# A change to a kernel

A Trainium2 kernel in raw Bass. Each change is traced through the code before it is run; then its result is given, and at the end why.

## The inputs

From the reference program:

~~~python
kernel_name = 'mk_vit_tower_postln_d2_tok_img1024_r4_203a34'
~~~

The reference program's inputs, by name, type and shape:

~~~text
x: float32 [4, 1, 512, 256]
L0_tok_w_qkv: float32 [768, 256]
L0_tok_b_qkv: float32 [768]
L0_tok_w_out: float32 [256, 256]
L0_tok_b_out: float32 [256]
L0_attn_wq: float32 [256, 256]
L0_attn_wk: float32 [256, 256]
L0_attn_wv: float32 [256, 256]
L0_attn_wg: float32 [256, 256]
L0_attn_wo: float32 [256, 256]
L0_ffn_router_weight: float32 [8, 256]
L0_ffn_router_bias: float32 [8]
L0_ffn_gate_up_proj: float32 [8, 256, 1024]
L0_ffn_gate_up_bias: float32 [8, 1024]
L0_ffn_down_proj: float32 [8, 512, 256]
L0_ffn_down_bias: float32 [8, 256]
L1_attn_Wq: float32 [256, 272]
L1_attn_bq: float32 [272]
L1_attn_Wk: float32 [256, 256]
L1_attn_bk: float32 [256]
L1_attn_Wv: float32 [256, 256]
L1_attn_bv: float32 [256]
L1_attn_Wo: float32 [256, 256]
L1_attn_bo: float32 [256]
L1_attn_qn_w: float32 [16]
L1_attn_kn_w: float32 [16]
L1_ffn_gate_w: float32 [8, 256]
L1_ffn_expert_bias: float32 [8]
L1_ffn_w_up: float32 [8, 352, 256]
L1_ffn_w_down: float32 [8, 256, 352]
L1_ffn_shared_w_up: float32 [352, 256]
L1_ffn_shared_w_down: float32 [256, 352]
~~~

## The kernel

This version passes the check below. Parts that the changes do not touch are left out, as marked.

~~~python
from contextlib import ExitStack
import numpy as np
import concourse.bass as bass
from concourse import mybir
F32 = mybir.dt.float32
BF16 = mybir.dt.bfloat16
I32 = mybir.dt.int32
U32 = mybir.dt.uint32
ALU = mybir.AluOpType
ACT = mybir.ActivationFunctionType
AX_X = mybir.AxisListType.X
P = 128
B = 4
S = 512
D = 256
H = 16
HD = D // H
KD = D // P
TT = S // P
NT = B * TT
# ... lines 21 to 29 left out
NU = (2 * B * S + E * (P - 1)) // P
# ... lines 31 to 37 left out
class Chain:
    def __init__(self, eng, sem):
        self.eng, self.sem, self.n = eng, sem, 0
    def mark(self, ins):
        ins.then_inc(self.sem, 1)
        self.n += 1
        return self.n
    def wait(self, n=None):
        self.eng.wait_ge(self.sem, self.n if n is None else n)
def semaphores(nc, ctx, prefix):
    taken = []
    def sem(name):
        taken.append(nc.alloc_semaphore(prefix + name))
        return taken[-1]
# ... lines 52 to 58 left out
def attention_order(kind):
# ... lines 60 to 65 left out
    else:
        prepare = [(t, "combine", t) for t in range(TT)] + [(4, "deviation_in", 0)]
        prepare += [(5 + t // 2, "normalise_in", t) for t in range(TT)] + [(7, "fetch", t) for t in range(TT)]
        prepare += [(7, "turn_h", 0), (7, "turn_h", 1)] + [(8 + t, "rows", t) for t in range(TT)]
        prepare += [(9 + t, "square", t) for t in range(TT)] + [(12, "root", 0)]
# ... lines 71 to 89 left out
    for u in range(-lead, B * H):
# ... lines 91 to 93 left out
        if softmax and u + lead < B * H:
# ... lines 95 to 107 left out
        fill += [(what, bb, i) for bb in range(ahead, B) for at, what, i in prepare if at == u - H * (bb - ahead)]
# ... lines 109 to 115 left out
    items += [("values", B - 1, TT * (HG - 1) + i) for i in range(TT)]
    items += [(what, B - 2, i) for at, what, i in finish if at >= H]
    items += [(what, B - 1, i) for _, what, i in finish]
    return items
def attention_weights(nc, kind, ctx, dram, sem):
# ... lines 121 to 126 left out
    w["first"] = [room("w_in", [P, KD, nw], dram[f"{kind}_w_in"].rearrange("(k p) n -> p k n", p=P))]
    w["rest"] = [room("w_o", [P, KD, D], dram[f"{kind}_w_o"].rearrange("(k p) n -> p k n", p=P))]
    if kind == "tok":
        w["first"].append(room("bias_qk", [P, 4], dram["tok_b_qk"]))
        w["rest"].append(room("bias_v", [P, D], dram["tok_b_v"].partition_broadcast(P)))
    if kind == "rms":
        w["first"] += [room("bias_in", [P, nw], dram["rms_b_in"].partition_broadcast(P)),
                       room("norm_w", [P, 2], dram["rms_norm_w"])]
    if kind == "ret":
        w["first"] += [room(x, [P, TT, 32 * 8], dram[x].rearrange("(t p) r -> p t r", p=P)) for x in ("cos", "sin")]
# ... lines 137 to 146 left out
def attention(nc, kind, env, dram):
    tok, ret, rmsn = kind == "tok", kind == "ret", kind == "rms"
    softmax = not ret
    htok, ident = env["htok"], env["ident"]
# ... lines 151 to 165 left out
    with ExitStack() as ctx:
        def sb(name, shape, dt=F32):
            return ctx.enter_context(nc.sbuf_tensor(f"{kind}_{name}", shape, dt))
        def ps(name, shape, dt=F32):
            return ctx.enter_context(nc.psum_tensor(f"{kind}_{name}", shape, dt))
        sem = semaphores(nc, ctx, f"{kind}_")
# ... lines 172 to 194 left out
        if not tok:
# ... lines 196 to 202 left out
            mv = sb("mv", [P, NT, 2])
            rstd = sb("rstd", [P, NT])
# ... lines 205 to 220 left out
        first_in = w["first_in"], 16 * len(w["first"])
        rest_in = w["rest_in"], 16 * len(w["rest"])
        x_in = [sem(f"x_in{i}") for i in range(2)]
        fetched = [sem(f"fetched{t}") for t in range(TT)] if rmsn else []
# ... lines 225 to 263 left out
        stats_ready = sem("stats_ready")
        normed = sem("normed")
# ... lines 266 to 290 left out
        def _(sp):
# ... lines 292 to 318 left out
            if ours:
                load_weights(sp, w, "first")
# ... lines 321 to 326 left out
            assert len(spare) <= B * H
            begun = set()
            late = []
            for what, b, i in order:
# ... lines 331 to 334 left out
                if what == "values_in" and tok and i == TT - 1 and b + 2 < B:
# ... lines 336 to 356 left out
        def _(pool):
# ... lines 358 to 364 left out
            for what, b, i in order:
                n = nth[what, b, i]
                if what == "fetch" and b + 1 < B:
                    if b >= 0:
                        pool.wait_ge(combined, TT * b + i + 1)
                    for k in range(2):
# ... lines 371 to 373 left out
                        ).then_inc(fetched[i], 16)
                if what == "deviation_in":
# ... lines 376 to 378 left out
                    chain.mark(pool.tensor_scalar(rstd_in[:, :], mv_in[:, :, 1], 1.0, LN_EPS, ALU.mult, ALU.add))
                    chain.wait()
                    pool.tensor_tensor(rstd_in[:, :], rstd_in[:, :], half[:, 0:TT], ALU.pow).then_inc(rstd_in_ready, 1)
                if what == "rows" and ret:
# ... lines 383 to 387 left out
                    chain.mark(pool.tensor_tensor(r[:, :, 0, :], a[:, :, 0, :], z[:, :, 1, :], ALU.subtract))
                    pool.tensor_tensor(r[:, :, 1, :], a[:, :, 1, :], z[:, :, 0, :], ALU.add).then_inc(rot_ready, 1)
                    chain.wait()
                    pool.wait_ge(rot_ready, n + 1)
                if what == "split":
                    pool.wait_ge(part1_ready, n + 1)
                    pool.tensor_tensor(parts[:, n % 2, 2, :], left[:, n % 2, :], parts[:, n % 2, 1, :],
                                       ALU.subtract).then_inc(parts_ready, 1)
                if what == "turn_max":
# ... lines 397 to 400 left out
                    chain.mark(pool.tensor_copy(mparts[:, 0, :], a))
                    chain.wait()
                    chain.mark(pool.tensor_tensor(r, a, mparts[:, 0, :], ALU.subtract))
                    chain.wait()
                    chain.mark(pool.tensor_copy(mparts[:, 1, :], r))
                    chain.wait()
                    pool.tensor_tensor(mparts[:, 2, :], r, mparts[:, 1, :], ALU.subtract).then_inc(mparts_ready, 1)
# ... lines 408 to 412 left out
                if what == "add_bias":
                    y = htok[:, TT * b + 2 * i:TT * b + 2 * i + 2, :]
# ... lines 415 to 419 left out
                if what == "deviation":
                    t = TT * b
                    pool.wait_ge(stats_ready, t + TT)
                    chain.mark(pool.tensor_scalar(rstd[:, t:t + TT], mv[:, t:t + TT, 1], 1.0, LN_EPS,
                                                  ALU.mult, ALU.add))
                    chain.wait()
                    pool.tensor_tensor(rstd[:, t:t + TT], rstd[:, t:t + TT], half[:, 0:TT],
                                       ALU.pow).then_inc(rstd_ready, 1)
        @block.tensor
        def _(pe):
# ... lines 430 to 440 left out
            def turn_h(b, k):
# ... lines 442 to 444 left out
                for t in range(TT):
                    mm = pe.transpose(dst[:, P * t:P * t + P], htok[:, TT * b + t, P * k:P * k + P], ident[:, :])
# ... lines 447 to 568 left out
            def turn_r(b, k):
                if k == 0:
                    pe.wait_ge(normed, TT * (b + 1))
                dst = use_out("turn_r", b, k)
                for t in range(TT):
                    mm = pe.transpose(dst[:, P * t:P * t + P], htok[:, TT * b + t, P * k:P * k + P], ident[:, :])
# ... lines 575 to 589 left out
        def _(act):
            act.wait_ge(*first_in)
            for what, b, i in order:
# ... lines 593 to 605 left out
                if what == "root":
# ... lines 607 to 610 left out
                    act.activation(rms[:, 0, :, :].rearrange("p t a -> p (t a)"),
                                   ssq[:, :, :].rearrange("p t a -> p (t a)"), ACT.Sqrt,
# ... lines 613 to 670 left out
        def _(dve):
# ... lines 672 to 674 left out
            for what, b, i in order:
                n = nth[what, b, i]
                if what == "combine":
                    dve.wait_ge(fetched[i], 16 * 2 * (b + 1))
                    y = htok[:, TT * b + i, :]
                    for k in range(2):
                        chain.mark(dve.scalar_tensor_tensor(out=y, in0=got[:, i, k, :],
                                                            scalar=back["weight"][:, TT * b + i, k:k + 1], in1=y,
                                                            op0=ALU.mult, op1=ALU.add))
                        chain.wait()
                    chain.mark(dve.bn_stats(stats[:, :], y))
                    chain.wait()
                    dve.bn_aggr(mv_in[:, i, :], stats[:, :]).then_inc(combined, 1)
                    dve.wait_ge(combined, n + 1)
                if what == "normalise_in":
                    dve.wait_ge(rstd_in_ready, b + 1)
                    y = htok[:, TT * b + i, :]
                    dve.tensor_scalar(y, y, mv_in[:, i, 0:1], rstd_in[:, i:i + 1], ALU.subtract,
                                      ALU.mult).then_inc(rows_in, 1)
                if what == "values_in" and n == 0:
                    dve.wait_ge(*rest_in)
                if what == "rows":
# ... lines 697 to 702 left out
                    else:
# ... lines 704 to 707 left out
                        dve.tensor_tensor(quad(xcos[:, :]), quad(src), both(cos[:, i, :]), ALU.mult)
                        dve.tensor_tensor(quad(xsin[:, :]), quad(src), both(sin[:, i, :]),
                                          ALU.mult).then_inc(rows_ready, 1)
# ... lines 711 to 716 left out
                if what == "norm":
                    if i == 0:
                        dve.wait_ge(roots_ready, b + 1)
                    chain.mark(dve.reciprocal(rms[:, 1, i, :], rms[:, 0, i, :]))
                    chain.wait()
                    r = spread(rms[:, 1, i, :].rearrange("p (a o) -> p a o", o=1), [P, 32, HD])
                    dve.tensor_tensor(heads(rot[:, i, :]), heads(rot[:, i, :]), r, ALU.mult).then_inc(rot_ready, 1)
                if what == "qk":
# ... lines 725 to 729 left out
                    if tok:
                        dve.scalar_tensor_tensor(out=left[:, n % 2, :], in0=src, scalar=bias_qk[:, i:i + 1], in1=part0,
                                                 op0=ALU.add, op1=ALU.subtract).then_inc(left_ready, 1)
                    elif rmsn:
                        dve.scalar_tensor_tensor(out=left[:, n % 2, :], in0=src, scalar=norm_w[:, i // 2:i // 2 + 1],
                                                 in1=part0, op0=ALU.mult, op1=ALU.subtract).then_inc(left_ready, 1)
                    else:
                        dve.tensor_tensor(left[:, n % 2, :], src, part0, ALU.subtract).then_inc(left_ready, 1)
# ... lines 738 to 744 left out
                if what == "turn_max":
# ... lines 746 to 749 left out
                    dve.tensor_scalar(negm[:, 0, :], src[0:H * TT // 2, 0:P], -1.0, None, ALU.mult).then_inc(negm_ready, 1)
# ... lines 751 to 762 left out
                if what == "scores" and ret and i % 2 == 0:
# ... lines 764 to 768 left out
                    dve.tensor_tensor(prob[:, hh % P_SLOTS, 0:S].rearrange("p (t n) -> p t n", n=P),
                                      score[:, 0, 0, :].rearrange("p (t n) -> p t n", n=P),
                                      spread(causal[:, :].rearrange("p (t n) -> p t n", t=1), [P, TT, P]),
                                      ALU.mult).then_inc(prob_diag, 1)
                if what == "turn_o":
# ... lines 774 to 777 left out
                    if ret:
                        dve.wait_ge(gate_ready, n + 1)
                        dve.tensor_tensor(heads(otok[:, i, :]), o[:, :, 0:HD], heads(gate[:, b % 2, i, :]),
                                          ALU.mult).then_inc(otok_ready, 1)
                        continue
                    r = rden[:, i, :]
                    if rmsn:
                        dve.wait_ge(gate_ready, n + 1)
                        chain.mark(dve.tensor_tensor(r, o[:, :, HD], gate[:, b % 2, i, :], ALU.mult))
                        chain.wait()
                        dve.reciprocal(r, r).then_inc(rden_step, 1)
                    else:
                        dve.reciprocal(r, o[:, :, HD]).then_inc(rden_step, 1)
                    dve.wait_ge(rden_step, n + 1)
                    dve.tensor_tensor(heads(otok[:, i, :]), o[:, :, 0:HD],
                                      spread(r.rearrange("p (h o) -> p h o", o=1), [P, H, HD]),
                                      ALU.mult).then_inc(otok_ready, 1)
                if what == "project_o":
                    dve.wait_ge(out_filled, out_at[what, b, i] + 1)
                    t = TT * b + 2 * i
                    y = htok[:, t:t + 2, :]
# ... lines 799 to 806 left out
                if what == "stats":
                    dve.wait_ge(y_ready, 2 * b + i // 2 + 1)
                    chain.mark(dve.bn_stats(stats[:, :], htok[:, TT * b + i, :]))
                    chain.wait()
                    dve.bn_aggr(mv[:, TT * b + i, :], stats[:, :]).then_inc(stats_ready, 1)
                    dve.wait_ge(stats_ready, n + 1)
                if what == "layernorm":
                    t = TT * b + i
                    dve.wait_ge(rstd_ready, b + 1)
                    dve.tensor_scalar(htok[:, t, :], htok[:, t, :], mv[:, t, 0:1], rstd[:, t:t + 1],
                                      ALU.subtract, ALU.mult).then_inc(normed, 1)
# ... lines 818 to 821 left out
def moe(nc, layer, env, dram):
    first = layer == 0
    htok, ident = env["htok"], env["ident"]
    rows_in, rows_out = dram[f"slots{layer}"], dram[f"results{layer}"]
    XT = F32 if first else BF16
    with ExitStack() as outer:
        def sbo(name, shape, dt=F32):
            return outer.enter_context(nc.sbuf_tensor(f"m{layer}_{name}", shape, dt))
# ... lines 830 to 832 left out
        if first:
# ... lines 834 to 841 left out
        with ExitStack() as ctx:
            def sb(name, shape, dt=F32):
                return ctx.enter_context(nc.sbuf_tensor(f"r{layer}_{name}", shape, dt))
            def ps(name, shape, dt=F32):
                return ctx.enter_context(nc.psum_tensor(f"r{layer}_{name}", shape, dt))
# ... lines 847 to 854 left out
            choice = sb("choice", [P, NT, E]) if not first else score
# ... lines 856 to 875 left out
            places = ps("places", [P, S])
            counts = ps("counts", [P, S])[:, 0:E]
            sofar = sb("sofar", [P, 2, NT, E])
            if first:
# ... lines 880 to 923 left out
            def _(sp):
                if first:
                    for dst, src in biases:
                        sp.dma_start(dst, src).then_inc(biases_in, 16)
                for dst, src in late:
                    sp.dma_start(dst, src).then_inc(weights_in, 16)
                if not first:
                    for i in range(2 * E):
                        e, up = i // 2, i % 2 == 0
                        if i >= 2:
                            sp.wait_ge(cast_done, i - 1)
                        n = KD * HIDP if up else HC * D
                        src = dram["m1_w_up" if up else "m1_w_dn"][e].rearrange("(k p) n -> p k n", p=P)
                        sp.dma_start(raw[:, i % 2, 0:n].rearrange("p (k n) -> p k n", k=KD if up else HC),
                                     src).then_inc(raw_in[i % 2], 16)
                else:
                    for dst, src in down:
                        sp.dma_start(dst, src).then_inc(down_in, 16)
                    sp.wait_ge(weights_in, 16 * len(late))
            @block.tensor
            def _(pe):
                def turn(b):
                    for k in range(KD):
                        u = KD * b + k
                        if u >= 2:
                            pe.wait_ge(ht_ready, u - 1)
                        for t in range(TT):
                            mm = pe.transpose(turned[:, u % 2, P * t:P * t + P], htok[:, TT * b + t, P * k:P * k + P],
                                              ident[:, :])
                        mm.then_inc(turned_filled, 1)
                def shared_up(b):
                    pe.wait_ge(ht_ready, KD * (b + 1))
                    if b == 0:
                        pe.wait_ge(weights_in, 16 * len(late))
                    for c in range(HC):
                        u = HC * b + c
                        if u >= 2:
                            pe.wait_ge(relu_ready, u - 1)
                        for k in range(KD):
                            mm = pe.matmul(shup[:, u % 2, :], s_up[:, k, P * c:P * c + P],
                                           hT[:, k, S * b:S * b + S], start=(k == 0), stop=(k == KD - 1))
                        mm.then_inc(up_filled, 1)
                def shared_down(b):
                    pe.wait_ge(hid_ready, HC * (b + 1))
                    for i in range(2):
                        u = 2 * b + i
                        if u >= 2:
                            pe.wait_ge(dn_read, u - 1)
                        for t in range(2):
                            for c in range(HC):
                                mm = pe.matmul(shdn[:, u % 2, D * t:D * t + D],
                                               hid[:, b % 2, c, P * (2 * i + t):P * (2 * i + t) + P],
                                               s_dn[:, c, :], start=(c == 0), stop=(c == HC - 1))
# ... lines 977 to 983 stand in the diff
                pe.wait_ge(ones_set, 1)
                flat = lambda a: a.rearrange("p n e -> p (n e)")
                pe.matmul(places[:, 0:NT * E], before[:, :], flat(both[:, :, :]), start=True, stop=False)
                pe.wait_ge(sofar_ready, 1)
# ... lines 988 to 993 stand in the diff
                        if n >= 2:
                            pe.wait_ge(bcast_read, n - 1)
                        pe.matmul(bcast[:, n % 2, 0:width], spread(ident[0:E, e:e + 1], [E, P]),
                                  brows[:, at:at + width], start=True, stop=True).then_inc(bcast_filled, 1)
                if not first:
                    for b in range(B):
                        if b + 1 < B:
                            shared_up(b + 1)
                        if b + 2 < B:
                            turn(b + 2)
                        shared_down(b)
            @block.scalar
            def _(act):
                if first:
                    act.wait_ge(logits_ready, 1)
                act.activation(score[:, :, :].rearrange("p n e -> p (n e)"),
                               logit[:, :, :].rearrange("p n e -> p (n e)"),
                               ACT.Exp if first else ACT.Sigmoid).then_inc(exp_ready, 1)
                if first:
                    for n, (e, at, width) in enumerate(spans):
                        dst = b_gu[:, e, at:at + width] if at < 2 * FI else b_dn[:, e, :]
                        act.wait_ge(bcast_filled, n + 1)
                        act.activation(dst, bcast[:, n % 2, 0:width], ACT.Copy).then_inc(bcast_read, 1)
                if not first:
                    def take(u):
                        act.wait_ge(turned_filled, u + 1)
                        b, k = u // KD, u % KD
                        act.activation(hT[:, k, S * b:S * b + S], turned[:, u % 2, :], ACT.Copy).then_inc(ht_ready, 1)
                    def cast(i):
                        e, up = i // 2, i % 2 == 0
                        n = KD * HIDP if up else HC * D
                        act.wait_ge(raw_in[i % 2], 16 * (i // 2 + 1))
                        dst = (w_up if up else w_dn)[:, e, :, :].rearrange("p k n -> p (k n)")
                        act.activation(dst, raw[:, i % 2, 0:n], ACT.Copy).then_inc(cast_done, 1)
                    def relu(b):
                        for c in range(HC):
                            act.wait_ge(up_filled, HC * b + c + 1)
                            if b >= 2 and c == 0:
# ... lines 1032 to 1044 stand in the diff
            def _(pool):
                pool.memset(ones[:, :], 1.0).then_inc(ones_set, 1)
                pool.wait_ge(slots_ready, 1)
                pool.wait_ge(*env["slots_cleared"][layer])
                for n in range(NT):
                    if not first:
                        pool.wait_ge(scaled_ready, n + 1)
                    for k in range(2):
                        src = htok[:, n, :] if first else scaled[:, n, k, :]
                        pool.indirect_dma_start(rows_in, bass.IndirectOffsetOnAxis(ap=slot[:, n, k:k + 1], axis=0),
                                                src, None).then_inc(sent, 16)
                pool.wait_ge(sent, 16 * 2 * NT)
            @block.vector
            def _(dve):
                chain = Chain(dve, dve_step)
                def then(ins):
                    chain.mark(ins)
                    chain.wait()
                def over_tiles(ap):
                    return spread(ap.rearrange("p (n e) -> p n e", n=1), [P, NT, E])
                def over_experts(ap, n=NT):
                    return spread(ap.rearrange("p (n e) -> p n e", e=1), [P, n, E])
                dve.wait_ge(*env["tables_in"])
                if first:
                    then(dve.tensor_tensor(logit[:, :, :], logit[:, :, :], over_tiles(rb[:, :]), ALU.add))
                    then(dve.tensor_reduce(top[:, :], logit[:, :, :], AX_X, ALU.max))
                    dve.tensor_tensor(logit[:, :, :], logit[:, :, :], over_experts(top[:, :]),
                                      ALU.subtract).then_inc(logits_ready, 1)
                    dve.wait_ge(exp_ready, 1)
                    then(dve.tensor_reduce(total[:, :], score[:, :, :], AX_X, ALU.add))
                    then(dve.reciprocal(total[:, :], total[:, :]))
                    then(dve.tensor_tensor(score[:, :, :], score[:, :, :], over_experts(total[:, :]), ALU.mult))
                else:
                    dve.wait_ge(exp_ready, 1)
                    then(dve.tensor_tensor(choice[:, :, :], score[:, :, :], over_tiles(rb[:, :]), ALU.add))
                for n in range(NT):
                    chain.mark(dve.max(max8[:, n, :], choice[:, n, :]))
                chain.wait()
                for n in range(NT):
                    chain.mark(dve.max_index(idx8[:, n, :], max8[:, n, :], choice[:, n, :]))
                chain.wait()
                for k in range(2):
                    chain.mark(dve.tensor_copy(idxf[:, k, :], idx8[:, :, k]))
                chain.wait()
                for k in range(2):
                    chain.mark(dve.tensor_tensor(pick[:, k, :, :], over_tiles(iota[:, 0:E]),
                                                 over_experts(idxf[:, k, :]), ALU.is_equal))
                chain.wait()
                dve.tensor_tensor(both[:, :, :], pick[:, 0, :, :], pick[:, 1, :, :], ALU.add).then_inc(both_ready, 1)
                dve.wait_ge(both_ready, 1)
                dve.memset(sofar[:, 0, 0:1, :], 0.0)
                then(dve.tensor_copy(sofar[:, 0, 1:NT, :], both[:, 0:NT - 1, :]))
                step, at = 1, 0
                while step < NT:
# ... lines 1099 to 1103 left out
                for k in range(2):
                    chain.mark(dve.tensor_tensor(prod[:, k, :, :], pick[:, k, :, :], score[:, :, :], ALU.mult))
                chain.wait()
                for k in range(2):
                    chain.mark(dve.tensor_reduce(weight[:, :, k], prod[:, k, :, :], AX_X, ALU.add))
                chain.wait()
# ... lines 1110 to 1113 left out
                then(dve.tensor_tensor(tri[:, :, :], upto[:, :, :],
                                       spread(tiles[:, :].rearrange("p (a b) -> p a b", a=1), [P, E, E]), ALU.mult))
                then(dve.tensor_reduce(upto_e[:, :], tri[:, :, :], AX_X, ALU.add))
                then(dve.tensor_tensor(base[:, :], upto_e[:, :], tiles[:, :], ALU.subtract))
                then(dve.tensor_scalar(base[:, :], base[:, :], float(P), None, ALU.mult))
                then(dve.tensor_tensor(place[:, :, :], places[:, 0:NT * E].rearrange("p (n e) -> p n e", e=E),
                                       over_tiles(base[:, :]), ALU.add))
                for k in range(2):
                    chain.mark(dve.tensor_tensor(prod[:, k, :, :], pick[:, k, :, :], place[:, :, :], ALU.mult))
                chain.wait()
                for k in range(2):
                    chain.mark(dve.tensor_reduce(slotf[:, k, :], prod[:, k, :, :], AX_X, ALU.add))
                chain.wait()
                dve.tensor_copy(slot[:, :, :].rearrange("p n k -> p k n"), slotf[:, :, :]).then_inc(slots_ready, 1)
                if not first:
                    def square(b):
                        for u in range(HC * b, HC * b + HC):
                            dve.wait_ge(relu_ready, u + 1)
                            x = hid[:, b % 2, u % HC, :]
                            dve.tensor_tensor(x, x, x, ALU.mult).then_inc(hid_ready, 1)
                    def scale(n):
                        dve.tensor_scalar(scaled[:, n, 0, :], htok[:, n, :], weight[:, n, 0:1], None, ALU.mult)
                        dve.tensor_scalar(scaled[:, n, 1, :], htok[:, n, :], weight[:, n, 1:2], None,
                                          ALU.mult).then_inc(scaled_ready, 1)
                    def join(u):
                        dve.wait_ge(dn_filled, u + 1)
                        y = htok[:, 2 * u:2 * u + 2, :]
                        dve.tensor_tensor(y, y, shdn[:, u % 2, :].rearrange("p (i d) -> p i d", d=D),
                                          ALU.add).then_inc(dn_read, 1)
                    for n in range(TT):
                        scale(n)
                    square(0)
                then(dve.tensor_tensor(cmp[:, :, :],
                                       spread(upto_e[:, :].rearrange("p (n e) -> p n e", n=1), [P, NI, E]),
                                       over_experts(iota[:, :], NI), ALU.is_le))
                then(dve.tensor_reduce(expf[:, :], cmp[:, :, :], AX_X, ALU.add))
                then(dve.tensor_scalar(expf[:, :], expf[:, :], float(E - 1), None, ALU.min))
                then(dve.tensor_copy(expert[:, :], expf[:, :]))
                if not first:
                    def every4(k):
                        return expf[:, k // 4 * 4:NI - 4 + k // 4 * 4].rearrange("p (i o) -> p i o", o=4)[:, :, k % 4]
                    then(dve.tensor_copy(packf[:, 0, :], every4(0)))
                    for k in range(1, 6):
                        dst = packf[:, k % 2, :] if k < 5 else packed[:, :]
                        then(dve.scalar_tensor_tensor(out=dst, in0=every4(k), scalar=float(E ** k),
                                                      in1=packf[:, 1 - k % 2, :], op0=ALU.mult, op1=ALU.add))
                if not first:
                    for b in range(B):
                        if b + 1 < B:
                            square(b + 1)
                            for n in range(TT * (b + 1), TT * (b + 2)):
                                scale(n)
                        dve.wait_ge(scaled_ready, TT * (b + 1))
                        dve.wait_ge(turned_filled, KD * (b + 1))
                        join(2 * b)
                        join(2 * b + 1)
        with ExitStack() as ctx:
            def sb(name, shape, dt=F32):
                return ctx.enter_context(nc.sbuf_tensor(f"t{layer}_{name}", shape, dt))
            def ps(name, shape, dt=F32):
                return ctx.enter_context(nc.psum_tensor(f"t{layer}_{name}", shape, dt))
            sem = semaphores(nc, ctx, f"t{layer}_")
            (tiles_first if first else tiles_second)(nc, env, sb, ps, sem, ctx, dict(
                rows_in=rows_in, rows_out=rows_out, expert=expert, packed=packed, w_dn=w_dn,
                **(dict(w_gu=w_gu, b_gu=b_gu, b_dn=b_dn, down_in=(down_in, 16 * E)) if first else dict(w_up=w_up))))
        if first:
            return
        with ExitStack() as ctx:
            def sb(name, shape, dt=F32):
                return ctx.enter_context(nc.sbuf_tensor(f"c{layer}_{name}", shape, dt))
            sem = semaphores(nc, ctx, f"c{layer}_")
            got = sb("got", [P, NT, 2, D], BF16)
            stats = sb("stats", [P, 6])
            mv = sb("mv", [P, NT, 2])
# ... lines 1188 to 1195 stand in the diff
            root_ready = sem("root_ready")
            normed = sem("normed")
            stored = sem("stored")
            block = ctx.enter_context(nc.Block())
            @block.gpsimd
            def _(pool):
                pool.memset(eps[:, :], LN_EPS).then_inc(eps_set, 1)
                for n in range(NT):
# ... lines 1204 to 1230 stand in the diff
                        chain.wait()
                    chain.mark(dve.bn_stats(stats[:, :], y))
# ... lines 1233 to 1240 stand in the diff
                for n in range(0, NT, 2):
                    sp.wait_ge(normed, n + 2)
                    sp.dma_start(out[:, n:n + 2, :], htok[:, n:n + 2, :]).then_inc(stored, 16)
                sp.wait_ge(stored, 16 * (NT // 2))
def in_steps(eng, first, last, step, unroll=2):
    turns = (last - first) // unroll
    if turns > 1:
        with eng.Fori(0, turns) as i:
            for d in range(unroll):
                step(i * unroll + (first + d), (first + d) % unroll)
    else:
        turns = 0
    for j in range(first + unroll * turns, last):
        step(j, j % unroll)
def tiles_first(nc, env, sb, ps, sem, ctx, t):
    ident, expert = env["ident"], t["expert"]
    KF = FI // P
    xin = sb("xin", [P, 2, D])
    xT = sb("xT", [P, 2, KD, P])
    g = sb("g", [P, 2, FI])
    u = sb("u", [P, 2, FI])
    sig = sb("sig", [P, 2, FI])
    act_t = sb("act", [P, 2, FI])
    aT = sb("aT", [P, 2, KF, P])
    y = sb("y", [P, 2, D])
    x_ps = ps("x_ps", [P, 2 * KD, P])
    g_ps = ps("g_ps", [P, 2, FI])
    u_ps = ps("u_ps", [P, 2, FI])
    a_ps = ps("a_ps", [P, KF, P])
    y_ps = ps("y_ps", [P, 2 * D])
    x_in = [sem(f"x_in{i}") for i in range(2)]
    x_turned = sem("x_turned")
    xT_ready = sem("xT_ready")
    g_filled = sem("g_filled")
    u_filled = sem("u_filled")
    g_ready = sem("g_ready")
    u_ready = sem("u_ready")
    g_min = sem("g_min")
    u_clip = sem("u_clip")
    sig_ready = sem("sig_ready")
    glu_ready = sem("glu_ready")
    a_ready = sem("a_ready")
    a_turned = sem("a_turned")
    aT_ready = sem("aT_ready")
    y_filled = sem("y_filled")
    y_ready = sem("y_ready")
    y_saved = [sem(f"y_saved{i}") for i in range(2)]
    block = ctx.enter_context(nc.Block())
    def of_expert(eng, j):
        return eng.value_load(expert[0:1, bass.ds(j, 1)], min_val=0, max_val=E - 1)
    @block.sync
    def _(sp):
        def rows(ap, j):
# ... lines 1294 to 1305 left out
    def _(pe):
        def turn_x(j, q, early=False):
            pe.wait_ge(x_in[q], 8 * (j - q) + 16)
            if not early:
# ... lines 1310 to 1313 left out
        def gate(j, q, early=False):
            e = of_expert(pe, j)
            pe.wait_ge(xT_ready, j + 1)
            if not early:
# ... lines 1318 to 1324 left out
        def up(j, q, e, early=False):
            if not early:
# ... lines 1327 to 1332 left out
        def turn_a(j, q, early=False):
            pe.wait_ge(a_ready, j + 1)
            if not early:
# ... lines 1336 to 1339 left out
        def down(j, q, early=False):
            e = of_expert(pe, j)
            pe.wait_ge(aT_ready, j + 1)
            if not early:
# ... lines 1344 to 1371 left out
        last = NU - 2
        e = gate(last + 1, 1 - last % 2)
        down(last - 2, last % 2)
        up(last + 1, 1 - last % 2, e)
        turn_a(last - 1, 1 - last % 2)
        down(last - 1, 1 - last % 2)
        turn_a(last, last % 2)
        down(last, last % 2)
        turn_a(last + 1, 1 - last % 2)
        down(last + 1, 1 - last % 2)
    @block.scalar
    def _(act):
# ... lines 1384 to 1410 left out
        last = NU - 1
        take_a(last - 2, last % 2)
        sigmoid(last, last % 2)
        save(last - 4, last % 2)
        take_a(last - 1, 1 - last % 2)
        save(last - 3, 1 - last % 2)
        take_a(last, last % 2)
        for j in range(last - 2, NU):
            save(j, j % 2)
    @block.gpsimd
    def _(pool):
        def step(j, q):
            pool.wait_ge(sig_ready, j + 1)
            pool.tensor_tensor(sig[:, q, :], sig[:, q, :], g[:, q, :], ALU.mult).then_inc(glu_ready, 1)
        in_steps(pool, 0, NU, step)
    @block.vector
    def _(dve):
        def hidden(j, q, early=False):
# ... lines 1429 to 1443 left out
            if not early:
                dve.wait_ge(a_turned, j - 1)
            dve.scalar_tensor_tensor(out=act_t[:, q, :], in0=u[:, q, :], scalar=1.0, in1=sig[:, q, :],
                                     op0=ALU.add, op1=ALU.mult).then_inc(a_ready, 1)
        def result(j, q, early=False):
            e = of_expert(dve, j)
            dve.wait_ge(y_filled, j + 1)
            if not early:
# ... lines 1452 to 1467 left out
def tiles_second(nc, env, sb, ps, sem, ctx, t):
    packed, ident = t["packed"], env["ident_bf"]
    HC = HIDP // P
    DEEP = 4
    xin = sb("xin", [P, DEEP, D], BF16)
# ... lines 1473 to 1475 left out
    y = sb("y", [P, DEEP, D], BF16)
    x_ps = [ps(f"x_ps{i}", [P, 2 * S], BF16) for i in range(2)]
    h_ps = [ps(f"h_ps{i}", [P, 512]) for i in range(2)]
    y_ps = [ps(f"y_ps{i}", [P, 512]) for i in range(2)]
    x_in = [sem(f"x_in{i}") for i in range(DEEP)]
    x_turned = sem("x_turned")
    xT_ready = sem("xT_ready")
    h_filled = sem("h_filled")
    h_ready = sem("h_ready")
    hsq_ready = sem("hsq_ready")
    y_filled = sem("y_filled")
    y_ready = sem("y_ready")
    y_saved = [sem(f"y_saved{i}") for i in range(DEEP)]
    block = ctx.enter_context(nc.Block())
    @block.sync
    def _(sp):
        def rows(ap, j):
            return ap[bass.ds(j * P, P), :]
        def load(j, q):
            sp.dma_start(xin[:, q, :], rows(t["rows_in"], j)).then_inc(x_in[q], 16)
        def step(j, q):
            sp.wait_ge(x_turned, j - DEEP + 1)
            load(j, q)
        for j in range(DEEP):
            load(j, j)
        in_steps(sp, DEEP, NU, step, DEEP)
        for q, s in enumerate(y_saved):
            sp.wait_ge(s, 16 * len(range(q, NU, DEEP)))
    @block.tensor
    def _(pe):
        def turn_x(j, q, early=False):
            pe.wait_ge(x_in[q], 16 // DEEP * (j - q) + 16)
            if not early:
                pe.wait_ge(xT_ready, j - 1)
            for k in range(KD):
                mm = pe.transpose(x_ps[q % 2][:, P * k:P * k + P], xin[:, q, P * k:P * k + P], ident[:, :])
            mm.then_inc(x_turned, 1)
        def of_experts(i):
            word = pe.value_load(packed[0:1, bass.ds(i, 1)], min_val=0, max_val=E ** 6 - 1)
            return [(word // E ** k) % E for k in range(6)]
        def up(j, q, e, early=False):
            pe.wait_ge(xT_ready, j + 1)
            if not early:
                pe.wait_ge(h_ready, j - 1)
            for c in range(HC):
                for k in range(KD):
                    mm = pe.matmul(h_ps[q % 2][:, P * c:P * c + P],
                                   t["w_up"][:, bass.ds(e, 1), k, P * c:P * c + P].rearrange("p o n -> p (o n)"),
                                   xT[:, q % 2, k, :], start=(k == 0), stop=(k == KD - 1))
            mm.then_inc(h_filled, 1)
        def down(j, q, e, early=False):
            pe.wait_ge(hsq_ready, j + 1)
            if not early:
                pe.wait_ge(y_ready, j - 1)
            for c in range(HC):
                mm = pe.matmul(y_ps[q % 2][:, 0:D], hsq[:, q % 2, c, :],
# ... lines 1532 to 1540 stand in the diff
                down(j - 1, d, e[d], early and d < 2)
        turn_x(0, 0, True)
        turn_x(1, 1, True)
        e = of_experts(0)
# ... lines 1545 to 1554 stand in the diff
            if j + 2 < NU:
                turn_x(j + 2, (j + 2) % DEEP)
            if j + 1 < NU:
                up(j + 1, (j + 1) % DEEP, e[j + 1 - done])
            down(j - 1, (j - 1) % DEEP, e[j - 1 - done])
    @block.scalar
    def _(act):
        def take_x(j, q):
            act.wait_ge(x_turned, j + 1)
            act.activation(xT[:, q % 2, :, :], x_ps[q % 2][:, 0:D].rearrange("p (k n) -> p k n", k=KD), ACT.Copy).then_inc(xT_ready, 1)
        def relu(j, q, early=False):
            act.wait_ge(h_filled, j + 1)
            if not early:
                act.wait_ge(hsq_ready, j - 1)
            act.activation(h[:, q % 2, :, :].rearrange("p c n -> p (c n)"), h_ps[q % 2][:, 0:HIDP],
                           ACT.Relu).then_inc(h_ready, 1)
        def save(j, q):
            act.wait_ge(y_ready, j + 1)
            act.dma_start(t["rows_out"][bass.ds(j * P, P), :], y[:, q, :]).then_inc(y_saved[q], 16)
        def step(j, q):
            take_x(j, q)
            relu(j - 1, (q - 1) % DEEP)
            save(j - 4, q)
        take_x(0, 0)
        take_x(1, 1)
        relu(0, 0, True)
        take_x(2, 2)
        relu(1, 1, True)
        take_x(3, 3)
        relu(2, 2)
        in_steps(act, 4, NU, step, DEEP)
        relu(NU - 1, (NU - 1) % DEEP)
        for j in range(NU - 4, NU):
            save(j, j % DEEP)
    @block.vector
    def _(dve):
        def square(j, q, early=False):
            dve.wait_ge(h_ready, j + 1)
            if not early:
                dve.wait_ge(y_filled, j - 1)
            x = h[:, q % 2, :, :]
            dve.tensor_tensor(hsq[:, q % 2, :, :], x, x, ALU.mult).then_inc(hsq_ready, 1)
        def result(j, q, early=False):
            dve.wait_ge(y_filled, j + 1)
            if not early:
                dve.wait_ge(y_saved[q], 16 // DEEP * (j - q))
            dve.tensor_copy(y[:, q, :], y_ps[q % 2][:, 0:D]).then_inc(y_ready, 1)
        def step(j, q):
            square(j, q)
            result(j - 2, (q - 2) % DEEP)
        for j in range(DEEP + 2):
            square(j, j % DEEP, j < 2)
            if j >= 2:
                result(j - 2, j - 2, True)
        in_steps(dve, DEEP + 2, NU, step, DEEP)
        for j in (NU - 2, NU - 1):
            result(j, j % DEEP)
# ... lines 1612 to 1619 left out
def vit_tower(nc, dram):
    with ExitStack() as ctx:
        htok = ctx.enter_context(nc.sbuf_tensor("htok", [P, NT, D], F32))
        ident = ctx.enter_context(nc.sbuf_tensor("ident", [P, P], F32))
# ... lines 1624 to 1637 left out
        tables_in = ctx.enter_context(nc.semaphore("tables_in"))
# ... lines 1639 to 1641 left out
        env = dict(htok=htok, logits=logits, ident=ident, ident_bf=ident_bf, tables_in=(tables_in, 16 * len(loads)),
                   slots_cleared=[(s, 16 * n) for s, n in zip(cleared, clears)], slot=slot, weight=weight,
                   experts_rows=dict(rows=dram["results0"], slot=slot, weight=weight), **tables)
        with ExitStack() as early:
            zeros = early.enter_context(nc.sbuf_tensor("zeros", [P, ZCOLS], F32))
            env["ret_weights"] = attention_weights(
                nc, "ret", early, dram, lambda name: ctx.enter_context(nc.semaphore(f"ret_{name}")))
            later = [(dst, src, tables_in) for dst, src in loads]
            w = env["ret_weights"]
            later += [(dst, src, w[f"{which}_in"]) for which in ("first", "rest") for dst, src in w[which]]
            for layer, zero in enumerate((zeros[:, :], zeros[:, :].bitcast(BF16))):
                flat = dram[f"slots{layer}"].rearrange("(p r) d -> p (r d)", p=P)
                per = ZCOLS * (layer + 1)
                later += [(flat[:, c * per:(c + 1) * per], zero, cleared[layer]) for c in range(clears[layer])]
            env["tok_spare"] = later
# ... lines 1657 to 1670 left out
def kernel(**inputs):
# ... lines 1672 to 1683 left out
    arrays = {
        "x": I["x"].reshape(B * S, D).T,
# ... lines 1686 to 1719 left out
    dram = {k[3:]: nc.dram_tensor(k, a.shape, _mybir.dt.from_np(a.dtype), kind="ExternalInput").ap()
            for k, a in arrays.items()}
    dram["out"] = nc.dram_tensor("out_0", (B * S, D), F32, kind="ExternalOutput").ap()
    dram["scratch"] = nc.dram_tensor("scratch", (B, 2, SK, H, S), BF16, kind="Internal").ap()
    for layer, dt in ((0, F32), (1, BF16)):
        dram[f"slots{layer}"] = nc.dram_tensor(f"slots{layer}", (NS * P, D), dt, kind="Internal").ap()
        dram[f"results{layer}"] = nc.dram_tensor(f"results{layer}", (NU * P, D), dt, kind="Internal").ap()
    vit_tower(nc, dram)
    r = _run(nc, [arrays], core_ids=[0])
    return r.results[0]["out_0"].reshape(B, S, D)
~~~

## The check

Each version is built for the chip and then run in the instruction-level simulator with its race detector on. The run must end, and the outputs must be finite and agree with the reference within bounds. A version can fail by a data race, a semaphore race, a deadlock, NaN or inf, wrong values, a read of memory that it has not written, or a refusal by the build. The simulator fills memory that was never written with NaN and refuses most reads of bytes that still belong to an earlier tile.

## Change 1, to the kernel above

~~~diff
--- before.py
+++ after.py
@@ -977,7 +977,6 @@
                         mm.then_inc(dn_filled, 1)
                 if not first:
                     turn(0)
-                    shared_up(0)
                     turn(1)
                 pe.wait_ge(*env["tables_in"])
                 pe.wait_ge(both_ready, 1)
@@ -988,6 +987,8 @@
                 pe.matmul(places[:, 0:NT * E], ones[:, :], flat(sofar[:, 1, :, :]), start=False, stop=True)
                 pe.matmul(counts, ones[:, :], sofar[:, 1, NT - 1, :], start=True, stop=False)
                 pe.matmul(counts, ones[:, :], both[:, NT - 1, :], start=False, stop=True).then_inc(places_filled, 1)
+                if not first:
+                    shared_up(0)
                 if first:
                     pe.wait_ge(biases_in, 16 * len(biases))
                     for n, (e, at, width) in enumerate(spans):
@@ -1032,13 +1033,15 @@
                                 act.wait_ge(dn_filled, 2 * (b - 1))
                             act.activation(hid[:, b % 2, c, :], shup[:, (HC * b + c) % 2, :],
                                            ACT.Relu).then_inc(relu_ready, 1)
-                    take(0)
-                    take(1)
+                    for u in range(2 * KD):
+                        take(u)
+                    relu(0)
                     for b in range(B):
-                        relu(b)
                         if b + 1 < B:
-                            take(2 * b + 2)
-                            take(2 * b + 3)
+                            relu(b + 1)
+                        if b + 2 < B:
+                            take(KD * (b + 2))
+                            take(KD * (b + 2) + 1)
                         for i in range(4 * b, 4 * b + 4):
                             cast(i)
             @block.gpsimd
@@ -1188,8 +1191,7 @@
             root = sb("root", [P, NT])
             rstd = sb("rstd", [P, NT])
             eps = sb("eps", [P, 1])
-            GRP = 1
-            fetched = [sem(f"fetched{i}") for i in range(NT // GRP)]
+            fetched = [sem(f"fetched{n}") for n in range(NT)]
             eps_set = sem("eps_set")
             dve_step = sem("dve_step")
             stats_ready = sem("stats_ready")
@@ -1204,27 +1206,19 @@
                     for k in range(2):
                         pool.indirect_dma_start(got[:, n, k, :], None, rows_out,
                                                 bass.IndirectOffsetOnAxis(ap=slot[:, n, k:k + 1], axis=0)
-                                                ).then_inc(fetched[n // GRP], 16)
+                                                ).then_inc(fetched[n], 16)
             @block.scalar
             def _(act):
                 act.wait_ge(eps_set, 1)
-                for g in range(NT // GRP):
-                    act.wait_ge(stats_ready, GRP * (g + 1))
-                    act.activation(root[:, GRP * g:GRP * g + GRP], mv[:, GRP * g:GRP * g + GRP, 1], ACT.Sqrt,
+                for n in range(NT):
+                    act.wait_ge(stats_ready, n + 1)
+                    act.activation(root[:, n:n + 1], mv[:, n, 1:2], ACT.Sqrt,
                                    bias=eps[:, 0:1]).then_inc(root_ready, 1)
             @block.vector
             def _(dve):
                 chain = Chain(dve, dve_step)
-                def normalise(g):
-                    dve.wait_ge(root_ready, g + 1)
-                    chain.mark(dve.reciprocal(rstd[:, GRP * g:GRP * g + GRP], root[:, GRP * g:GRP * g + GRP]))
-                    chain.wait()
-                    for n in range(GRP * g, GRP * g + GRP):
-                        dve.tensor_scalar(htok[:, n, :], htok[:, n, :], mv[:, n, 0:1], rstd[:, n:n + 1],
-                                          ALU.subtract, ALU.mult).then_inc(normed, 1)
-                for n in range(NT):
-                    if n % GRP == 0:
-                        dve.wait_ge(fetched[n // GRP], 16 * 2 * GRP)
+                def combine(n):
+                    dve.wait_ge(fetched[n], 16 * 2)
                     y = htok[:, n, :]
                     for k in range(2):
                         chain.mark(dve.tensor_tensor(y, y, got[:, n, k, :], ALU.add))
@@ -1233,8 +1227,17 @@
                     chain.wait()
                     dve.bn_aggr(mv[:, n, :], stats[:, :]).then_inc(stats_ready, 1)
                     dve.wait_ge(stats_ready, n + 1)
-                    if n % GRP == GRP - 1:
-                        normalise(n // GRP)
+                def normalise(n):
+                    dve.wait_ge(root_ready, n + 1)
+                    chain.mark(dve.reciprocal(rstd[:, n:n + 1], root[:, n:n + 1]))
+                    chain.wait()
+                    dve.tensor_scalar(htok[:, n, :], htok[:, n, :], mv[:, n, 0:1], rstd[:, n:n + 1],
+                                      ALU.subtract, ALU.mult).then_inc(normed, 1)
+                for n in range(NT + 1):
+                    if n < NT:
+                        combine(n)
+                    if n:
+                        normalise(n - 1)
             @block.sync
             def _(sp):
                 out = dram["out"].rearrange("(t p) d -> p t d", p=P)
@@ -1532,9 +1535,8 @@
                                t["w_dn"][:, bass.ds(e, 1), c, :].rearrange("p o n -> p (o n)"),
                                start=(c == 0), stop=(c == HC - 1))
             mm.then_inc(y_filled, 1)
-        def four_steps(i, early=False):
-            e = of_experts(i)
-            for d in range(DEEP):
+        def steps(i, e, places, early=False):
+            for d in places:
                 j = i * DEEP + (d + 1)
                 turn_x(j + 2, (d + 3) % DEEP)
                 up(j + 1, (d + 2) % DEEP, e[d + 2])
@@ -1545,10 +1547,15 @@
         up(0, 0, e[0], True)
         turn_x(2, 2)
         up(1, 1, e[1], True)
-        four_steps(0, True)
+        steps(0, e, range(DEEP), True)
         last = (NU - 2 - DEEP) // DEEP
-        with pe.Fori(1, last + 1) as i:
-            four_steps(i)
+        assert last % 2 == 0
+        with pe.Fori(0, last // 2) as i:
+            e = of_experts(i * 2 + 1)
+            steps(i * 2 + 1, e, range(DEEP - 1))
+            later = of_experts(i * 2 + 2)
+            steps(i * 2 + 1, e, [DEEP - 1])
+            steps(i * 2 + 2, later, range(DEEP))
         e = of_experts(last + 1)
         done = DEEP * (last + 1)
         for j in range(done + 1, NU + 1):
~~~

### Trace

1. Hunks in order.
   - PE, second MoE layer: `shared_up(0)` moves from between `turn(0)` and `turn(1)` to after the `counts` matmuls. It touches `shup`, `hT`, `up_filled`, `ht_ready`, `relu_ready`, `weights_in`.
   - ACT, same block: four `take`s, then `relu(0)`; each trip then does `relu(b + 1)`, two `take`s of batch b+2, four casts. It touches `hT`, `turned`, `hid`, `dn_filled`, `cast_done`.
   - Final combine: `GRP = 1` disappears and `fetched` is named per tile.
   - ACT root: `mv[:, n, 1:2]` replaces a grouped slice.
   - DVE: `combine` becomes a function, and `normalise(n - 1)` follows `combine(n)`. It touches `stats`, `mv`, `root`, `rstd`, `htok`.
   - `tiles_second`, PE: `four_steps` becomes `steps(i, e, places, early)`, and the Fori covers two groups per trip with the second word loaded early.

2. Can the PE stall in `turn(1)`? KD = 256/128 = 2, so u = 2 waits `ht_ready` ≥ 1 and u = 3 waits ≥ 2. ACT runs `take(0)` to `take(3)` straight after the sigmoid activation, which has no wait when `first` is false. `take(0)` and `take(1)` need `turned_filled` 1 and 2, given by `turn(0)`. Takes 2 and 3 then need 3 and 4. Each PE wait is met by an earlier take, so no cycle arises.

3. The PE next waits for `both_ready`, `ones_set` and `sofar_ready`. DVE needs only tables and `exp_ready` before `both_ready`; the prefix loop is partly left out, but `sofar` is built from `both`. `relu_ready` first appears on DVE in `square(0)`, after `slots_ready`. Moving `shared_up(0)` behind these matmuls therefore creates no circular need on printed lines.

4. Does the move disturb accumulation? `places` and `counts` each come from a separate [P, S] fp32 tensor, one 2 KiB bank each. `shup[:, u % 2, :]` is 512 fp32 wide, again one bank per slot. The Trainium skill says a first matmul clears bits only over the bank holding its output. The `counts` group is closed by `stop=True` before `shared_up(0)` anyway.

5. `shared_up(0)` waits `ht_ready` ≥ 2 and `weights_in`, then u ≥ 2 waits `relu_ready` ≥ u − 1. ACT is in `relu(0)` by then, waiting `up_filled` 1, 2, and so on. Two slots alternate normally.

6. First loop trip, b = 0. PE: `shared_up(1)` needs `ht_ready` ≥ 4, supplied by the four initial takes. ACT: `relu(1)` writes `hid[:, 1]`, a fresh slot. PE `turn(2)` has u = 4, 5 waiting `ht_ready` 3, 4, already met; ACT `take(4)`, `take(5)` follow with `turned_filled` 5, 6. PE `shared_down(0)` needs `hid_ready` ≥ HC from `square(0)`, which needs only `relu(0)`.

7. Middle trip, b = 1. ACT finishes casts 0–3, which need only the raw loads; SP's reload waits `cast_done` from earlier casts. `relu(2)` rewrites `hid[:, 0]`: does it overtake a reader? The wait is `dn_filled` ≥ 2*(2−1) = 2, reached when both halves of `shared_down(0)` finish. Those were issued before `shared_up(2)`, and they themselves waited for the squares. `shared_up(2)` needs `ht_ready` ≥ 6, given by takes 4 and 5. `turn(3)` needs `ht_ready` 5 and 6. Takes 6 and 7 follow `relu(2)`, matching the PE order up-then-turn.

8. Next trip, b = 2. `relu(3)` waits `dn_filled` ≥ 4, from `shared_down(1)`. That needs `square(1)` and `dn_read` up to 2, and DVE trip 0 does `square(1)`, then `join(0)` and `join(1)`. PE `shared_up(3)` needs `ht_ready` ≥ 8, met by takes 6 and 7. No takes remain, since b + 2 = 4 is excluded. Casts 8–11 and 12–15 finish the list; this agrees with 2E = 16 for E = 8.

9. Could a join alter `htok` before its transpose reads it? `join(2*b)` is preceded by `dve.wait_ge(turned_filled, KD * (b + 1))`. At b = 1 that is 4, set by `turn(1)`'s last transpose. The transpose reads are finished by then.

10. Final combine: `fetched[n]` receives two DMAs of 16, and the wait is 32, the full count the Trainium skill requires before DMA data may be read. With GRP = 1 the old value was also 32, so names and totals agree.

11. New DVE order: combine 0; combine 1, normalise 0; …; combine 15, normalise 14; normalise 15. `stats` is one buffer: `bn_aggr(n)` is followed by `dve.wait_ge(stats_ready, n + 1)`, so the next `bn_stats` cannot overwrite it early. `normalise(0)` waits `root_ready` ≥ 1, given by ACT after `stats_ready` ≥ 1; the last waits 16, from root 15. ACT reads `mv[:, n, 1:2]`, shape [P, 1], matching `root[:, n:n + 1]`, while DVE writes `mv[:, n+1, :]`: different bytes.

12. The Trainium skill warns that a [P,1] scalar made by the preceding DVE operation reads stale without a semaphore. `rstd` is marked and `chain.wait()` follows before `tensor_scalar`; `mv` was waited through `stats_ready`. The unwaited `tensor_scalar` on `htok[:, n−1]` is followed by work on `htok[:, n+1]`, which is disjoint. SP stores after `normed` ≥ n + 2, and `normed` still rises in tile order.

13. `steps`: NU = (4096 + 8·127)//128 = 5112//128 = 39. `last` = 33//4 = 8, so the assertion holds. Fori(0, 4) covers groups 1,2; 3,4; 5,6; 7,8, as Fori(1, 9) did. Group 0 uses the `e = of_experts(0)` still printed above. The tail starts with `of_experts(9)` and done = 36.

14. Which word serves each use? Group i word holds tiles 4i to 4i+5. With d = 3, `up(j + 1)` takes e[5] for tile 4i+5 and `down(j - 1)` takes e[3]. The early `later` load comes before that place, but the place is passed `e`, not `later`. Group 2i+2 then takes later[0] for tile 4(2i+2) in its first `down`. Largest turned tile: i = 8, d = 3, j = 36, j + 2 = 38, within 39.

15. Symbolic waits: first trip, i = 0, d = 0: j = 5, `turn_x(7, 3)` waits x_in[3] ≥ 4·4 + 16 = 32, its second load. Last trip, d = 3: `turn_x(38, 2)` waits 4·36 + 16 = 160, the tenth load of slot 2. PE instruction order over tiles is unchanged.

16. Could two live words run out of registers or one go stale? `tiles_first` already holds `e = gate(last + 1, …)` across a `down` that loads another expert, then uses it in `up`. The count of `of_experts` calls in the text stays four: it was 0, group 0, loop, tail and is now 0, two in the loop, tail. The Trainium skill does not say how many registers exist, so this remains a small uncertainty.

17. Weighing: no ordering, value or bounds fault emerged. The riskiest new access is `relu(2)` rewriting `hid[:, 0]` earlier in ACT's order, closed by `act.wait_ge(dn_filled, 2 * (b - 1))`. The interleaved `stats` reuse is closed by `dve.wait_ge(stats_ready, n + 1)`. Register pressure in the doubled Fori is the residual risk. The forecast is a pass.

Verdict before the run: it passes the check (chance of passing: 88 in 100).

### Result

The version passed the check.

## Why change 1 passed

A near version deadlocked:

~~~text
DeadlockException: Deadlock detected!
simulate(): machine quiescent with 63 timeline(s) still parked — deadlock:
  core 0 I-11737: parked on SemWait { wait: SyncWait { sync_type: semaphore, id: 122, ant_name: Some("r1_cast_done"), wait_mode: sem_ge_imm, wait_value: Some(1), wait_reg: None }, receive_overhead_ns: 0 }
  core 0 I-11809: parked on SemWait { wait: SyncWait { sync_type: semaphore, id: 124, ant_name: Some("r1_relu_ready"), wait_mode: sem_ge_imm, wait_value: Some(4), wait_reg: None }, receive_overhead_ns: 29 }
[cut]
~~~

From that version to this one:

~~~diff
--- before.py
+++ after.py
@@ -1036,6 +1036,8 @@
                     for u in range(2 * KD):
                         take(u)
+                    relu(0)
                     for b in range(B):
-                        relu(b)
+                        if b + 1 < B:
+                            relu(b + 1)
                         if b + 2 < B:
                             take(KD * (b + 2))
~~~

The fragile place is ACT's order against PE's. With `take(0)` to `take(3)` done first, PE's trip 0 issues `shared_up(1)` before `turn(2)`. `relu_ready` is 3 after `relu(0)` if HC is 3, a value the message implies and no printed line gives. `shared_up(1)` then runs u = 3, 4, 5, and `pe.wait_ge(relu_ready, u - 1)` at u = 5 needs 4, which only `relu(1)` supplies. The first activation of `relu(1)` in turn needs only `up_filled` 4, from u = 3, which PE has already issued. The line `relu(b + 1)`, ahead of `take(KD * (b + 2))`, keeps the queues in step.

The near version kept `relu(b)` there. ACT did `relu(0)`, then `take(4)`, which waits for `turned_filled` 5 from `turn(2)`, queued on PE behind the stuck `shared_up(1)`. I-11809, parked on `r1_relu_ready` ≥ 4, is likely PE at u = 5 or DVE's `square(1)` at u = 3, since both wait for 4. I-11737, on `r1_cast_done` ≥ 1, is likely SP at i = 2: the casts come after the blocked take. The rule comes from the code: each engine's stream waits in its written order, so a producer must not stand behind a wait that needs its own consumer.

On a chip. No chip run of this version is shown, and a pass in the simulator leaves that open.

The trace in hindsight. The forecast was right. Steps 6 and 7 decided it: they put `relu(1)` before `take(4)` and note "matching the PE order up-then-turn". Step 6 counts only `ht_ready` for `shared_up(1)`, not the wait for `relu_ready` 4 that stopped the near version, and the last step names `hid` reuse as the riskiest access instead.

Step 16 is false: "The count of `of_experts` calls in the text stays four". Before the change the printed text has three calls, in `four_steps`, the start and the tail; four were emitted, as after.

Steps 8 and 13 rest on E = 8; steps 3 and 4 rest partly on left-out lines. The pass settles the register doubt of step 16 for this build.

To carry over. When a software pipeline is shifted by a batch on one engine, write both engines' per-trip orders side by side and count every two-slot back-pressure wait, here `relu_ready` in `shared_up(1)`, not just the data-ready ones.
